# A change to a kernel

A Trainium2 kernel in raw Bass. Each change is traced through the code before it is run; then its result is given, and at the end why.

## The inputs

From the reference program:

~~~python
kernel_name = 'mk_adj_resnorm_d4_adj_64_3a7f29'
~~~

The reference program's inputs, by name, type and shape:

~~~text
x: float32 [3327, 64]
adj: float32 [3327, 3327]
L0_gnn_W: float32 [2, 128, 64]
L1_gnn_t: float32 [1]
L2_gnn_weight: float32 [64, 64]
L2_gnn_bias: float32 [64]
L3_gnn_W: float32 [64, 64]
L3_gnn_Theta: float32 [64, 64]
L3_gnn_Wq: float32 [64, 64]
L3_gnn_bq: float32 [64]
L3_gnn_Wv: float32 [64, 64]
L3_gnn_bv: float32 [64]
~~~

## The kernel

This version passes the check below. Parts that the changes do not touch are left out, as marked.

~~~python
from contextlib import ExitStack
import concourse.bass as bass
import numpy as np
from concourse import mybir
F32 = mybir.dt.float32
BF16 = mybir.dt.bfloat16
I16 = mybir.dt.int16
I8 = mybir.dt.int8
ALU = mybir.AluOpType
ACT = mybir.ActivationFunctionType
X = mybir.AxisListType.X
RMAX = bass.bass_isa.ReduceOp.max
RADD = bass.bass_isa.ReduceOp.add
N = 3327
D = 64
P = 128
NB = (N + P - 1) // P
NP = NB * P
HALF = NP // 2
HB = NB // 2
RING = 4
EARLY_RING = 8
BANK = 512
# ... lines 24 to 31 stand in the diff
HUGE = 1e30
NEIGHBOURS = 100
DECAY_SHIFT = 27
MARK = 1 << 14
THETA0, THETA_MAX, LAM = 0.000244, 0.0003, 0.1
EARLY_WEIGHTS = ["w0_agg", "w0_self", "w1_agg", "w1_self", "decay_w"]
# ... lines 38 to 41 left out
BASE = {}
_n = 0
for _name, _count in PASSES:
    BASE[_name] = _n
# ... lines 46 to 48 left out
DESCENDING = {"hop1"}
AGGS = ["hop0", "hop1", "ode", "decay", "edge0", "down0", "up0", "edge1", "down1", "up1"]
PRODUCTS = ["att0", "cos0", "att1", "cos1"]
# ... lines 52 to 63 left out
def steps_of(name):
    return 3 * RING if name.startswith("att") else RING
def piece_place(name, k, c):
    if name.startswith("att"):
        return (4 * k + c) % 3, 3
    return ((0, 2), (1, 2), (2, 5), (0, 3))[c] if k % 2 == 0 else ((1, 3), (2, 3), (0, 3), (1, 3))[c]
# ... lines 70 to 72 left out
def build_program(nc, adj, adj_t, x_nodes, x_feat, early_weights, late_weights, rows, bq, consts, decay_consts, x_kept, out):
    ctx = ExitStack()
    with ctx:
        def sb(name, cols, dt):
            return ctx.enter_context(nc.sbuf_tensor(name, [P, cols], dt))
        def sem(name):
            return ctx.enter_context(nc.semaphore(name))
# ... lines 80 to 83 left out
        pairs = sb("pairs", 2 * NP, F32)
        prod = [pairs[:, i * NP:(i + 1) * NP] for i in range(2)]
        agg_f = pairs[:, 0:HALF]
# ... lines 87 to 96 stand in the diff
            off[0] += words
            return a
# ... lines 99 to 128 stand in the diff
        decay_bias, value_bias, query_bias = rowt[:, 0:D], rowt[:, D:2 * D], rowt[:, 2 * D:2 * D + 1]
        cst = sb("cst", 2 * P + 2 * NB, F32)
        ident, twice = cst[:, 0:P], cst[:, P:2 * P]
        real, not_real = cst[:, 2 * P:2 * P + NB], cst[:, 2 * P + NB:2 * P + 2 * NB]
        ident_b = sb("ident_b", P, BF16)
        zeros_b = sb("zeros_b", P, BF16)
        ones_b = sb("ones_b", BANK, BF16)
# ... lines 136 to 138 left out
        small = {n: sb(n, NB, F32) for n in
                 ("mean", "var", "structural", "colsum", "imp", "comp", "blocked", "norm", "rnorm",
                  "conn", "node_z", "node_e", "dv", "edeg")}
        tiny = {n: sb(n, 1, F32) for n in ("pmax", "gmax", "ngmax", "psum_", "gsum", "thr", "query_shift")}
# ... lines 143 to 149 left out
        ps = ctx.enter_context(nc.psum_tensor("ps", [P, 8 * BANK], F32))
        def bank(b, cols=BANK, at=0):
            return ps[:, b * BANK + at:b * BANK + at + cols]
        def by_half(t):
# ... lines 154 to 171 stand in the diff
        early_loaded = [sem(f"early_loaded{i}") for i in range(EARLY_RING)]
        block_done = sem("block_done")
        stat_ready = sem("stat_ready")
        const_loaded = sem("const_loaded")
        consts_made = sem("consts_made")
        consts_cast = sem("consts_cast")
        evac_act = sem("evac_act")
        evac_dve = sem("evac_dve")
# ... lines 180 to 184 left out
        dve_chain = sem("dve_chain")
# ... lines 186 to 198 left out
        kept_read = sem("kept_read")
        proj_psum = sem("proj_psum")
        proj_read = sem("proj_read")
# ... lines 202 to 223 stand in the diff
        exp_done = sem("exp_done")
        rz_done = sem("rz_done")
        rz_ready = sem("rz_ready")
        row_cut = sem("row_cut")
        pruned = sem("pruned")
# ... lines 229 to 249 left out
        block = ctx.enter_context(nc.Block())
# ... lines 251 to 270 left out
        def slot_of(name, k):
            return place_of(name, k)[0]
        @block.sync
        def _(sp):
            sp.dma_start(xw[:, :], x_nodes).then_inc(const_loaded, 16)
            sp.dma_start(xt, x_feat).then_inc(const_loaded, 16)
            sp.dma_start(cst[:, :], consts).then_inc(const_loaded, 16)
            sp.dma_start(early_wt, early_weights).then_inc(const_loaded, 16)
# ... lines 279 to 285 stand in the diff
                def load(k, i):
                    n = BASE[name] + k
                    row = i * (-ring * P) + (NB - 1 - k) * P if down_rows else i * (ring * P) + k * P
                    row = row if isinstance(row, int) else sp.snap(row)
                    used = n + 1 + EARLY_RING - ring
                    sp.wait_ge(block_done, EARLY_RING + EARLY if name == "edge0" and k < 2 else i * ring + used)
                    slot, loaded, _ = place_of(name, k)
                    if quarter is None:
                        src, dst = source[bass.ds(row, P), :], slot[:, :]
                    else:
                        src = source[bass.ds(row, P), :].rearrange("p (h n) -> p h n", h=2)
                        src = src[:, :, quarter * QUART:(quarter + 1) * QUART]
                        dst = slot[:, 0:2 * QUART].rearrange("p (h n) -> p h n", h=2)
# ... lines 299 to 313 left out
            for it in range(2):
# ... lines 315 to 323 left out
                if it == 1:
                    sp.wait_ge(down_ready, 2)
                    sp.dma_start(xw[:, :], x_kept).then_inc(kept, 16)
                stream(f"up{it}", adj_t)
            sp.wait_ge(out_ready, 1)
            sp.dma_start(out, blocks3(cur[:, :])[:, :, :]).then_inc(stored, 16)
            sp.wait_ge(stored, 16)
        @block.gpsimd
        def _(pool):
            pool.memset(zeros_b[:, :], 0.0).then_inc(consts_made, 1)
            pool.memset(ones_b[:, :], 1.0).then_inc(consts_made, 1)
# ... lines 335 to 345 stand in the diff
                    pool.wait_ge(block_done, i * ring + (BASE[name] + k + EARLY_RING - 1))
                    at = i * (-ring * D) + (NB - 1 - k) * D if name in DESCENDING else i * (ring * D) + k * D
                    pool.tensor_copy(stat[:, k % 2 * D:(k % 2 + 1) * D], source[:, bass.ds(at, D)])\
                        .then_inc(stat_ready, 1)
                each_block(pool, copy, ring)
            def feed_decay(q):
                def copy(k, i):
                    pool.wait_ge(decay_used, i * EARLY_RING + (q * NB + k + 3))
                    at = i * (-EARLY_RING * 3 * D) + (NB - 1 - k) * 3 * D
                    pool.tensor_copy(stat3[k % 2], support3[:, bass.ds(at, 3 * D)]).then_inc(stat_ready, 1)
# ... lines 356 to 370 left out
            pool.wait_ge(support_ready, 1)
            feed_decay(0)
            feed_decay(1)
# ... lines 374 to 390 stand in the diff
                feed(f"down{it}", cur)
                pool.wait_ge(up_ready, it + 1)
                feed(f"up{it}", cur)
        @block.tensor
        def _(pe):
            pe.sem_inc(block_done, EARLY_RING)
            pe.sem_inc(piece_read, 5)
# ... lines 398 to 405 left out
            def mm(o, l, r, start=True, stop=True):
                return pe.matmul(o, l, r, start=start, stop=stop, skip_group_check=True)
            def aggregate(name, pruned_base=None, between=None):
                ring = ring_of(name)
                def step(k, i):
                    if pruned_base is None:
                        slot = landed(pe, name, k, i)
                    else:
                        slot = slot_of(name, k)
                        pe.wait_ge(pruned, i * ring + (pruned_base + k + 1))
                    pe.wait_ge(stat_ready, i * ring + (stats_before[name] + k + 1))
                    s = stat[:, k % 2 * D:(k % 2 + 1) * D]
                    for o, w in HALF_CHUNKS:
                        for h in range(2):
                            last = mm(ps[h * D:(h + 1) * D, o:o + w], s, slot[:, h * HALF + o:h * HALF + o + w],
                                      start=k == 0)
                    last.then_inc(block_done, 1)
# ... lines 423 to 429 stand in the diff
                with pe.Fori(0, (NB - first) // ring) as i:
                    for k in range(first, first + ring):
                        step(k, i)
            def fold(e, right, first=4, also=None):
                pe.wait_ge(evac_act, e + 1)
                pe.wait_ge(evac_dve, e + 1)
                return to_nodes(agg_f, right, first, also)
            def to_nodes(left, right, first, also=None):
                for b in range(HB):
                    o = ps[:, first * BANK + b * P:first * BANK + (b + 1) * P]
                    last = mm(o, left[:, b * P:(b + 1) * P], right, stop=also is None)
                    if also is not None:
                        last = mm(o, xt[:, b * P:(b + 1) * P], also, start=False)
                return last
            def to_features(source, first):
                for b in range(HB):
                    for h in range(2):
                        last = mm(ps[h * D:(h + 1) * D, first * BANK + b * P:first * BANK + (b + 1) * P],
                                  source[:, (h * HB + b) * D:(h * HB + b + 1) * D], ident)
                return last
            def on_both_partition_halves(left, right, h, first):
# ... lines 451 to 462 stand in the diff
            aggregate("hop0")
            fold(0, W["w0_agg"], also=W["w0_self"]).then_inc(folded, 1)
            features_round(1)
# ... lines 466 to 475 left out
            for q in range(2):
# ... lines 477 to 490 left out
                def step(k, i, last_block=False, q=q, marks=marks, own_bits=own_bits):
                    dw = decay[k % 2].bitcast(BF16)
                    for c, (o, w) in enumerate(QUART_CHUNKS):
# ... lines 494 to 502 left out
                        for part in range(3):
                            for s in range(2):
                                last = mm(ps[s * D:(s + 1) * D, (4 + 2 * q + c) * BANK:(4 + 2 * q + c) * BANK + w],
                                          stat3[k % 2][:, part * D:(part + 1) * D],
                                          dw[:, s * QUART + o:s * QUART + o + w], start=False)
                    last.then_inc(decay_used, 1)
# ... lines 509 to 514 left out
                with pe.Fori(0, NB // EARLY_RING) as i:
                    for k in range(EARLY_RING):
                        step(k, i)
# ... lines 518 to 549 stand in the diff
                        w = min(w, N - o)
# ... lines 551 to 592 stand in the diff
                                        ident)
                last.then_inc(colsum_t, 1)
            for it in range(2):
# ... lines 596 to 600 left out
                def between(k, it=it):
                    if k == 1:
                        on_both_partition_halves(W["query_w"], xt, 0, 4).then_inc(query_half, 1)
                    elif k == 5:
                        pe.wait_ge(query_f32, 2 * it + 1)
                        on_both_partition_halves(W["query_w"], xt, 1, 4).then_inc(query_half, 1)
# ... lines 607 to 645 stand in the diff
                pe.wait_ge(up_ready, it + 1)
                def turn(k, i, c, it=it):
                    o, w = HALF_CHUNKS[c]
                    if c == 0:
                        pe.wait_ge(col_ready, i * RING + (it * NB + k + 1))
                    pe.wait_ge(up_pruned, i * (4 * RING) + (4 * (it * NB + k) + c + 1))
                    for h in range(2):
                        for t in range(0, w, P):
                            last = mm(bank(4 + 2 * (c % 2) + h, P, t),
                                      sign_cols[k % 2][:, h * HALF + o + t:h * HALF + o + t + P], ident_b[:, :])
                    last.then_inc(signs_t, 1)
# ... lines 657 to 679 left out
        def _(act):
            def evac(n_done, e):
                act.wait_ge(block_done, EARLY_RING + n_done)
                act.activation(agg_f[:, 0:2 * BANK], ps[:, 0:2 * BANK], ACT.Copy).then_inc(evac_act, 1)
# ... lines 684 to 709 left out
            for q in range(2):
                def relu(k, i, q=q):
                    act.wait_ge(decay_used, i * EARLY_RING + (q * NB + k + 3))
                    for c, (o, w) in enumerate(QUART_CHUNKS):
                        act.wait_ge(tri_done, i * (4 * EARLY_RING) + (4 * (q * NB + k) + 2 * c + 1))
                        dst = decay[k % 2].bitcast(I16)[:, o:o + w]
                        act.activation(dst, bank(c, w), ACT.Relu).then_inc(relu_act, 1)
                each_block(act, relu, EARLY_RING)
# ... lines 718 to 745 stand in the diff
                                   accum_out=rowsum[:, k % 2:k % 2 + 1]).then_inc(exp_done, 1)
                each_block(act, lambda k, i: exps(k, i, 2 * it))
                def node_exp(r):
# ... lines 749 to 767 stand in the diff
                    act.wait_ge(row_cut, i * RING + (it * NB + k + 1))
# ... lines 769 to 775 stand in the diff
                root(small["dv"][:, :], small["node_z"][:, :], deg_sq, it + 1, deg_rt)
                evac(BASE[f"up{it}"], 5 + 3 * it)
                act.wait_ge(down_ready, it + 1)
                def columns(k, i):
                    act.wait_ge(signs_t, i * (4 * RING) + (4 * (it * NB + k) + 4))
                    at = i * (RING * P) + k * P
                    dst = sign_cols[k % 2].rearrange("p (b n) -> p b n", b=NB)
                    act.activation(dst, signs3[:, :, bass.ds(at, P)], ACT.Copy).then_inc(col_ready, 1)
# ... lines 784 to 788 left out
        def _(dve):
            links = [0]
            def link(ins):
                links[0] += 1
                ins.then_inc(dve_chain, 1)
                dve.wait_ge(dve_chain, links[0])
            def evac(n_done, cols=HALF - 2 * BANK):
                dve.wait_ge(block_done, EARLY_RING + n_done)
                dve.tensor_copy(agg_f[:, 2 * BANK:HALF], ps[:, 2 * BANK:HALF]).then_inc(evac_dve, 1)
# ... lines 798 to 801 left out
            def layernorm():
# ... lines 803 to 806 left out
                for h in range(2):
                    b = slice(h * HB, (h + 1) * HB)
                    dve.tensor_tensor(s[:, b], s[:, b], per_node(mean[:, :])[:, b], ALU.subtract).then_inc(centred, 1)
                for h in range(2):
                    b = slice(h * HB, (h + 1) * HB)
                    dve.wait_ge(squared, 2 * lns[0] + h + 1)
                    last = dve.tensor_reduce(mean[:, b], q[:, b], axis=X, op=ALU.add)
                link(last)
                dve.tensor_scalar(mean[:, :], mean[:, :], 1.0 / D, None, ALU.mult).then_inc(ln_var, 1)
                lns[0] += 1
                dve.wait_ge(ln_sd, lns[0])
                link(dve.reciprocal(small["var"][:, :], small["var"][:, :]))
# ... lines 819 to 826 stand in the diff
            dve.wait_ge(tanh_done, 1)
            link(dve.tensor_tensor(scr_a, scr_a, xw[:, :], ALU.add))
            layernorm().then_inc(x_ready, 1)
# ... lines 830 to 854 left out
            for q in range(2):
# ... lines 856 to 863 left out
                with dve.Fori(0, NB // EARLY_RING) as i:
                    for k in range(EARLY_RING):
                        dve.wait_ge(decay_used, i * EARLY_RING + (q * NB + k + 3))
# ... lines 867 to 872 left out
            dve.tensor_copy(agg_f[:, QUART:HALF], bank(6, QUART)).then_inc(evac_dve, 1)
            dve.wait_ge(folded, 4)
            dve.wait_ge(biased, 1)
            link(dve.tensor_tensor(by_half(scr_a), node_psum(0), by_half(scr_b), ALU.add))
# ... lines 877 to 892 stand in the diff
                    landed(dve, name, k, i * (steps // RING))
# ... lines 894 to 905 stand in the diff
                g, steps = PRODUCTS.index(name), steps_of(name)
                dve.wait_ge(piece_read, i * (4 * steps) + ((g * NB + k) * 4 + 4 + 5))
                one = slice(k % 2, k % 2 + 1)
                dve.tensor_reduce(negmax[:, one], max4[:, 4 * (k % 2):4 * (k % 2) + 4], axis=X, op=ALU.max, negate=True)\
                    .then_inc(negmax_ready, 1)
                if name.startswith("att"):
                    dve.memset(gates[:, 8 + k % 2:9 + k % 2], 0.0).then_inc(block_done, 1)
            def product_pass(name, scale, finish=None):
# ... lines 914 to 916 left out
                def block(k, i):
                    product_piece(name, k, i, 0)
                    if finish is not None:
                        scale(k - 1, i)
                    product_piece(name, k, i, 1)
                    if finish is None:
                        scale(k - 1, i)
                    product_piece(name, k, i, 2)
                    product_piece(name, k, i, 3)
                    product_max(name, k, i)
                    if finish is not None:
                        finish(k - 1, i)
# ... lines 929 to 939 left out
            def column_sums(g, dst):
                dve.wait_ge(colsum_t, g + 1)
                for h, rows_, cols, at in ((0, (0, 4), 3, 0), (1, (0, 2), 3, 12), (1, (2, 4), 4, 18)):
                    v = bank(6 + h).rearrange("p (s r z) -> p r s z", r=4, z=32)[:, rows_[0]:rows_[1], 0:cols, 0]
                    o = dst[:, at:at + (rows_[1] - rows_[0]) * cols].rearrange("p (r s) -> p r s", s=cols)
                    last = dve.tensor_copy(o, v)
                return last
            def node_softmax(r, threshold, dst):
                dve.tensor_reduce(tiny["pmax"][:, :], small["node_z"][:, :], axis=X, op=ALU.max).then_inc(part_max, 1)
                dve.wait_ge(all_max, r + 1)
                dve.tensor_scalar(tiny["ngmax"][:, :], tiny["gmax"][:, :], -1.0, None, ALU.mult).then_inc(soft_bias, 1)
                dve.wait_ge(all_sum, r + 1)
                link(dve.tensor_scalar(tiny["thr"][:, :], tiny["gsum"][:, :], threshold, None, ALU.mult))
                link(dve.tensor_scalar(dst, small["node_e"][:, :], tiny["thr"][:, :], None, ALU.is_ge))
            for it in range(2):
# ... lines 955 to 961 stand in the diff
                dve.tensor_copy(by_half(xw[:, :]), node_psum(4)).then_inc(proj_read, 1)
                dve.wait_ge(proj_read, it + 1)
                link(dve.tensor_tensor(scr_b, xw[:, :], xw[:, :], ALU.mult))
                link(dve.tensor_reduce(S["imp"], blocks3(scr_b), axis=X, op=ALU.add))
                dve.tensor_scalar(S["imp"], S["imp"], 1e-16, None, ALU.max).then_inc(struct_sq, 1)
# ... lines 967 to 980 stand in the diff
                    dve.wait_ge(rz_done, i * steps + (it * NB + k + 1))
# ... lines 982 to 993 stand in the diff
                link(dve.tensor_scalar(S["imp"], S["structural"], 0.5, None, ALU.mult))
                link(dve.scalar_tensor_tensor(out=S["imp"], in0=S["colsum"], scalar=0.5 / N, in1=S["imp"],
                                              op0=ALU.mult, op1=ALU.add))
                link(dve.tensor_tensor(S["imp"], S["imp"], real, ALU.mult))
# ... lines 998 to 1020 stand in the diff
                    at = bass.ds(i * RING + k, 1)
                    dve.scalar_tensor_tensor(out=cut[:, one], in0=rowsum[:, one], scalar=th_edge,
                                             in1=S["blocked"][:, at], op0=ALU.mult, op1=ALU.add).then_inc(row_cut, 1)
                def prune(k, i):
                    one = slice(k % 2, k % 2 + 1)
                    at = bass.ds(i * RING + k, 1)
                    slot = slot_of(f"cos{it}", k)
                    dve.wait_ge(row_cut, i * RING + (it * NB + k + 1))
                    dve.scalar_tensor_tensor(out=slot[:, 0:N], in0=prod[k % 2][:, 0:N], scalar=cut[:, one],
                                             in1=slot[:, 0:N], op0=ALU.is_ge, op1=ALU.mult,
                                             accum_out=S["conn"][:, at]).then_inc(pruned, 1)
# ... lines 1032 to 1086 left out
def kernel(x, adj, L0_gnn_W, L1_gnn_t, L2_gnn_weight, L2_gnn_bias, L3_gnn_W, L3_gnn_Theta, L3_gnn_Wq, L3_gnn_bq,
# ... lines 1088 to 1092 left out
    def nodes(a):
        return np.ascontiguousarray(a.reshape(NB, P, -1).transpose(1, 0, 2).reshape(P, -1))
    x, adj = f(x), f(adj)
    xp = np.zeros((NP, D), np.float32)
# ... lines 1097 to 1102 stand in the diff
        t = np.zeros((P, P), np.float32)
        t[:D, :D] = t[D:, D:] = m
        return t
    early = np.concatenate([twice_diagonal(m) for m in
                            (w0[0, :D], w0[0, D:], w0[1, :D], w0[1, D:], f(L2_gnn_weight))], 1)
    late = np.concatenate([twice_diagonal(m) for m in (f(L3_gnn_W), f(L3_gnn_Theta), f(L3_gnn_Wv))]
                          + [np.tile(f(L3_gnn_Wq), (2, 2))], 1)
# ... lines 1110 to 1112 left out
    twice = np.tile(np.eye(D, dtype=np.float32), (2, 2))
    real = np.ones((P, NB), np.float32)
    real[N - (NB - 1) * P:, NB - 1] = 0
    consts = np.concatenate([eye, twice, real, np.where(real > 0, 0, -HUGE).astype(np.float32)], 1)
# ... lines 1117 to 1123 stand in the diff
    args = [nc.dram_tensor(n, a.shape, F32, kind="ExternalInput").ap() for n, a in arrays.items()]
    kept = nc.dram_tensor("x_kept", (P, NB * D), F32, kind="Internal").ap()
    out = nc.dram_tensor("out", (P, NB, D), F32, kind="ExternalOutput").ap()
# ... lines 1127 to 1130 left out
~~~

## The check

Each version is built for the chip and then run in the instruction-level simulator with its race detector on. The run must end, and the outputs must be finite and agree with the reference within bounds. A version can fail by a data race, a semaphore race, a deadlock, NaN or inf, wrong values, a read of memory that it has not written, or a refusal by the build. The simulator fills memory that was never written with NaN and refuses most reads of bytes that still belong to an earlier tile.

## Change 1, to the kernel above

~~~diff
--- before.py
+++ after.py
@@ -24,8 +24,7 @@
 HALF_CHUNKS = [(o, min(BANK, HALF - o)) for o in range(0, HALF, BANK)]
 QUART = HALF // 2
 QUART_CHUNKS = [(o, min(BANK, QUART - o)) for o in range(0, QUART, BANK)]
-PIECE = NP // 4
-PIECES = [(o, min(PIECE, NP - o)) for o in range(0, NP, PIECE)]
+PIECE = HALF // 4
 ROW_CHUNKS = [(3 * P * c, 3 * P) for c in range(6)] + [(18 * P, 4 * P), (22 * P, 4 * P)]
 LO, HI = slice(0, D), slice(D, P)
 LN_EPS = 1e-5
@@ -87,10 +86,9 @@
         col_rows = pairs[:, HALF:HALF + 2 * BANK]
         xw = sb("xw", NB * D, F32)
         cur = sb("cur", NB * D, F32)
-        right12 = sb("right12", NP, BF16)
-        right21 = sb("right21", NP, BF16)
-        right31 = sb("right31", NP, BF16)
-        cos13 = cur[:, :].bitcast(BF16)
+        hats = sb("hats", NP + HALF, F32)
+        hat_left, hat_right = hats[:, 0:NP], hats[:, NP:NP + HALF]
+        early_b, late_b, decay_b = (hats[:, i * HALF:(i + 1) * HALF].bitcast(BF16) for i in range(3))
         off = [0]
         def work(words):
             a = arena[:, off[0]:off[0] + words]
@@ -99,30 +97,22 @@
         xt = work(HALF)
         scr_a = work(NB * D)
         scr_b = work(NB * D)
-        full = work(NP)
-        rest = work(NP)
-        part1 = work(NP // 2).bitcast(BF16)
-        part2 = work(NP // 2).bitcast(BF16)
-        part3 = work(NP // 2).bitcast(BF16)
-        query12 = work(NP // 2).bitcast(BF16)
-        query13 = work(NP // 2).bitcast(BF16)
+        query = work(NP)
+        edge_right = work(HALF)
+        diagonals = work(HALF).bitcast(BF16)
         assert off[0] <= NB * NP // 4
         early_slots = slots + [arena[:, NB * NP // 4 - i * NP:NB * NP // 4 - (i - 1) * NP]
                                for i in range(1, EARLY_RING - RING + 1)]
-        hat12, hat21 = (full[:, i * NP // 2:(i + 1) * NP // 2].bitcast(BF16) for i in range(2))
-        hat31, hat13 = (rest[:, i * NP // 2:(i + 1) * NP // 2].bitcast(BF16) for i in range(2))
-        diagonals = part1
-        mask_row = part2
-        support3 = full.bitcast(BF16)[:, 0:NB * 3 * D]
+        support3 = query.bitcast(BF16)[:, 0:NB * 3 * D]
         nbr = [pairs[:, HALF + i * QUART:HALF + (i + 1) * QUART].bitcast(BF16) for i in range(4)]
         decay = [pairs[:, HALF + (4 + i) * QUART:HALF + (5 + i) * QUART] for i in range(2)]
-        tri = right31[:, 0:P]
-        rest_tri = right31[:, P:2 * P]
-        start_bits = right31[:, 2 * P:3 * P]
-        stat3 = [right31[:, (3 + 2 * i) * P:(3 + 2 * i) * P + 3 * D] for i in range(2)]
-        sign_cols = [right12[:, :], right21[:, :]]
+        tri = decay_b[:, 0:P]
+        rest_tri = decay_b[:, P:2 * P]
+        start_bits = decay_b[:, 2 * P:3 * P]
+        stat3 = [decay_b[:, (3 + 2 * i) * P:(3 + 2 * i) * P + 3 * D] for i in range(2)]
+        sign_cols = [early_b, late_b]
         wt = sb("wt", len(LATE_WEIGHTS) * P, F32)
-        early_wt = right12[:, :].bitcast(F32)[:, 0:len(EARLY_WEIGHTS) * P]
+        early_wt = hats[:, 0:len(EARLY_WEIGHTS) * P]
         W = {n: t[:, i * P:(i + 1) * P] for names, t in ((EARLY_WEIGHTS, early_wt), (LATE_WEIGHTS, wt))
              for i, n in enumerate(names)}
         rowt = sb("rowt", 2 * D + 1, F32)
@@ -154,18 +144,16 @@
             return t.rearrange("p (h b d) -> p h b d", h=2, d=D)
         def node_psum(first):
             return ps[:, first * BANK:first * BANK + NB * D].rearrange("p (b h d) -> p h b d", h=2, d=D)
-        def halves_psum():
-            return ps[:, :].rearrange("p (h n) -> p h n", h=2)[:, :, 0:HALF]
-        def two(t):
-            return t.rearrange("p (h n) -> p h n", h=2)
         def per_node(t):
             return t.unsqueeze(2).to_broadcast([P, NB, D])
         def per_node4(t):
             return t.rearrange("p (h b) -> p h b", h=2).unsqueeze(3).to_broadcast([P, 2, HB, D])
         def per_feature4(t):
             return t.unsqueeze(1).unsqueeze(1).to_broadcast([P, 2, HB, D])
-        def stacked(t):
-            return t.rearrange("p (b c d) -> p b c d", c=2, d=D)
+        def pieces3(t, c):
+            return t[:, 0:NP].rearrange("p (h n) -> p h n", h=2)[:, :, c * PIECE:(c + 1) * PIECE]
+        def pieces_psum(buf):
+            return ps[:, 2 * buf * BANK:2 * (buf + 1) * BANK].rearrange("p (h n) -> p h n", h=2)[:, :, 0:PIECE]
         def blocks3(t):
             return t.rearrange("p (b d) -> p b d", d=D)
         slot_loaded = [sem(f"slot_loaded{i}") for i in range(RING)]
@@ -202,22 +190,15 @@
         struct_sq = sem("struct_sq")
         struct_done = sem("struct_done")
         query_f32 = sem("query_f32")
-        parts = sem("parts")
-        cut_act = sem("cut_act")
-        stack_act = sem("stack_act")
-        cut_ready = sem("cut_ready")
-        pool_chain = sem("pool_chain")
-        hat_parts = sem("hat_parts")
-        turned = sem("turned")
-        turned_dve = sem("turned_dve")
-        turned_act = sem("turned_act")
+        shift_ready = sem("shift_ready")
+        hat_ready = sem("hat_ready")
+        hat_psum = sem("hat_psum")
+        hat_copied = sem("hat_copied")
         diagonal_ready = sem("diagonal_ready")
         mask_psum = sem("mask_psum")
-        mask_ready = sem("mask_ready")
         right_ready = sem("right_ready")
         query_half = sem("query_half")
         value_psum = sem("value_psum")
-        dup_psum = sem("dup_psum")
         piece_ready = sem("piece_ready")
         piece_read = sem("piece_read")
         negmax_ready = sem("negmax_ready")
@@ -279,7 +260,7 @@
             sp.dma_start(wt[:, :], late_weights).then_inc(const_loaded, 16)
             sp.dma_start(rowt[:, 0:2 * D], rows).then_inc(const_loaded, 16)
             sp.dma_start(rowt[:, 2 * D:2 * D + 1], bq).then_inc(const_loaded, 16)
-            sp.dma_start(full[:, 0:2 * P], decay_consts).then_inc(const_loaded, 16)
+            sp.dma_start(query[:, 0:2 * P], decay_consts).then_inc(const_loaded, 16)
             def stream(name, source, quarter=None):
                 ring = ring_of(name)
                 down_rows = quarter is not None or name in DESCENDING
@@ -335,11 +316,6 @@
             pool.memset(ones32[:, :], 1.0).then_inc(consts_made, 1)
             pool.memset(start_bits, -float(MARK - NEIGHBOURS * P) / P).then_inc(consts_made, 1)
             pool.memset(eps_t[:, :], LN_EPS).then_inc(consts_made, 1)
-            steps = [0]
-            def linked(ins):
-                steps[0] += 1
-                ins.then_inc(pool_chain, 1)
-                pool.wait_ge(pool_chain, steps[0])
             def feed(name, source):
                 ring = ring_of(name)
                 def copy(k, i):
@@ -374,17 +350,6 @@
             for it in range(2):
                 pool.wait_ge(value_ready, it + 1)
                 feed(f"edge{it}", scr_a)
-                pool.wait_ge(cut_ready, 2 * it + 2)
-                hat = blocks3(scr_a)
-                p1, p2, p3 = stacked(hat12)[:, :, 0], stacked(hat12)[:, :, 1], stacked(hat31)[:, :, 0]
-                linked(pool.tensor_tensor(hat, blocks3(cur[:, :]), per_node(small["rnorm"][:, :]), ALU.mult))
-                linked(pool.tensor_copy(p1, hat))
-                linked(pool.tensor_tensor(hat, hat, p1, ALU.subtract))
-                linked(pool.tensor_copy(p2, hat))
-                linked(pool.tensor_tensor(p3, hat, p2, ALU.subtract))
-                for dst, part, src in ((hat21, 0, p2), (hat21, 1, p1), (hat31, 1, p1), (hat13, 0, p1), (hat13, 1, p3)):
-                    last = pool.tensor_copy(stacked(dst)[:, :, part], src)
-                last.then_inc(hat_parts, 1)
                 node_softmax(2 * it)
                 node_softmax(2 * it + 1)
                 pool.wait_ge(down_ready, it + 1)
@@ -423,7 +388,7 @@
                 if between is None:
                     each_block(pe, step, ring)
                     return
-                first = 10
+                first = 22
                 for k in range(first):
                     step(k, 0)
                     between(k)
@@ -451,12 +416,6 @@
                 for o, w in HALF_CHUNKS:
                     last = mm(bank(first, w, o), left[h * D:(h + 1) * D, :], right[h * D:(h + 1) * D, o:o + w])
                 return last
-            def to_stack(source, half, first):
-                dst = ps[:, first * BANK:(first + 2) * BANK].bitcast(BF16)
-                for b in range(HB):
-                    at = (half * HB + b) * P
-                    last = pe.transpose(dst[:, b * P:(b + 1) * P], source[:, at:at + P], ident_b[:, :])
-                last.then_inc(turned, 1)
             def features_round(r):
                 pe.wait_ge(x_ready, r)
                 to_features(cur[:, :], 0).then_inc(xt_psum, 1)
@@ -518,32 +477,26 @@
                 step(NB - 2, 0)
                 step(NB - 1, 0, last_block=True)
             fold(3, ident, first=0).then_inc(folded, 1)
-            def product(name, left12, left13, before_sums=None, after_sums=None):
-                it = PRODUCTS.index(name) // 2
-                steps = steps_of(name)
+            def product(name, left, right):
                 g = PRODUCTS.index(name)
-                sums = name.startswith("att")
+                it, sums = g // 2, name.startswith("att")
                 for b in (6, 7):
                     mm(bank(b), zeros_b[:, :], ones_b[:, :])
-                def piece(k, i, c):
-                    at = i * (steps * P) + k * P
-                    o, w = PIECES[c]
+                def piece(k, c):
                     buf, ago = piece_place(name, k, c)
                     if not sums and k == 0:
                         pe.wait_ge(right_ready, 2 * it + c // 2 + 1)
-                    pe.wait_ge(piece_read, i * (steps * 4) + ((g * NB + k) * 4 + c + 1 - ago + 5))
-                    for n, (left, right) in enumerate(((left12, right12), (left12, right21), (left13, right31))):
-                        for s in range(0, w, BANK):
-                            v = min(BANK, w - s)
-                            last = mm(bank(2 * buf, v, s), left[:, bass.ds(at, P)], right[:, o + s:o + s + v],
-                                      start=n == 0)
+                    pe.wait_ge(piece_read, (g * NB + k) * 4 + c + 1 - ago + 5)
+                    for h, side in enumerate((LO, HI)):
+                        last = mm(bank(2 * buf + h, PIECE), left[side, k * P:(k + 1) * P],
+                                  right[side, c * PIECE:(c + 1) * PIECE])
                     last.then_inc(piece_ready, 1)
-                def columns(k, i):
+                def columns(k):
                     if sums:
-                        pe.wait_ge(rz_ready, i * steps + (g // 2 * NB + k + 1))
+                        pe.wait_ge(rz_ready, it * NB + k + 1)
                         moving, s = prod[k % 2], rz32[:, k % 2 * 32:(k % 2 + 1) * 32]
                     else:
-                        pe.wait_ge(pruned, i * RING + (g // 2 * 2 * NB + k + 1))
+                        pe.wait_ge(pruned, it * 2 * NB + k + 1)
                         moving, s = slot_of(name, k), ones32[:, :]
                     for c, (o, w) in enumerate(ROW_CHUNKS):
                         r = c % 4
@@ -551,42 +504,31 @@
                         last = mm(ps[32 * r:32 * r + 32, (6 + c // 4) * BANK:(6 + c // 4) * BANK + w], s,
                                   moving[:, o:o + w], start=False)
                     last.then_inc(product_free if sums else block_done, 1)
-                    return last
                 for k in range(2):
                     for c in range(4):
-                        piece(k, 0, c)
+                        piece(k, c)
                 if sums:
-                    with pe.Fori(0, NB // steps) as i:
-                        for k in range(2, 2 + steps):
-                            piece(k, i, 0)
-                            columns(k - 2, i)
-                            piece(k, i, 1)
-                            piece(k, i, 2)
-                            piece(k, i, 3)
+                    for k in range(2, NB):
+                        piece(k, 0)
+                        columns(k - 2)
+                        piece(k, 1)
+                        piece(k, 2)
+                        piece(k, 3)
                 else:
-                    def block(k, i, last_block=False):
-                        piece(k, i, 3)
-                        if not last_block:
-                            piece(k + 1, i, 0)
-                            piece(k + 1, i, 1)
-                        columns(k - 2, i)
-                        if not last_block:
-                            piece(k + 1, i, 2)
                     for c in range(3):
-                        piece(2, 0, c)
-                    with pe.Fori(0, NB // RING - 1) as i:
-                        for k in range(2, 2 + RING):
-                            block(k, i)
-                    for k in range(NB - RING, NB):
-                        block(k, 0, last_block=k == NB - 1)
-                columns(NB - 2, 0)
-                if before_sums is not None:
-                    pe.wait_ge(piece_read, (g + 1) * NB * 4 + 5)
-                    before_sums()
-                columns(NB - 1, 0)
+                        piece(2, c)
+                    for k in range(2, NB):
+                        piece(k, 3)
+                        if k + 1 < NB:
+                            piece(k + 1, 0)
+                            piece(k + 1, 1)
+                        columns(k - 2)
+                        if k + 1 < NB:
+                            piece(k + 1, 2)
+                columns(NB - 2)
+                columns(NB - 1)
+                pe.wait_ge(piece_read, (g + 1) * NB * 4 + 5)
                 mm(bank(5, 1), zeros_b[:, :], ones_b[:, 0:1]).then_inc(colsum_psum, 1)
-                if after_sums is not None:
-                    after_sums()
                 pe.wait_ge(colsum_sbuf, g + 1)
                 for t in range(8):
                     last = pe.transpose(ps[:, 6 * BANK + t * P:6 * BANK + (t + 1) * P], col_rows[:, t * P:(t + 1) * P],
@@ -607,39 +549,28 @@
                     elif k == 9:
                         pe.wait_ge(query_f32, 2 * it + 2)
                         to_nodes(xt, W["hyper_w"], 4).then_inc(proj_psum, 1)
+                    elif k == 13:
+                        pe.wait_ge(proj_read, it + 1)
+                        pe.wait_ge(hat_ready, it + 1)
+                        to_features(scr_b, 4).then_inc(hat_psum, 1)
+                    elif k == 16:
+                        pe.wait_ge(hat_copied, 3 * it + 1)
+                        on_both_partition_halves(twice, hat_right, 0, 4).then_inc(hat_psum, 1)
+                    elif k == 19:
+                        pe.wait_ge(hat_copied, 3 * it + 2)
+                        on_both_partition_halves(twice, hat_right, 1, 4).then_inc(hat_psum, 1)
                 aggregate(f"edge{it}", between=between)
                 pe.wait_ge(evac_act, 5 + 3 * it)
                 pe.wait_ge(evac_dve, 5 + 3 * it)
-                pe.wait_ge(proj_read, it + 1)
+                pe.wait_ge(hat_copied, 3 * it + 3)
+                product(f"att{it}", query, edge_right)
+                pe.wait_ge(diagonal_ready, it + 1)
                 for h in range(2):
-                    last = on_both_partition_halves(twice, agg_f, h, 4 * h)
-                last.then_inc(dup_psum, 1)
-                pe.wait_ge(cut_ready, 2 * it + 2)
-                def first_stack(it=it):
-                    pe.wait_ge(hat_parts, it + 1)
-                    to_stack(hat12, 0, 0)
-                    to_stack(hat12, 1, 2)
-                def second_stack(it=it):
-                    to_stack(hat21, 0, 4)
-                    pe.wait_ge(turned_dve, 4 * it + 1)
-                    to_stack(hat21, 1, 0)
-                product(f"att{it}", query12, query13, first_stack, second_stack)
-                pe.wait_ge(turned_dve, 4 * it + 2)
-                to_stack(hat31, 0, 2)
-                pe.wait_ge(turned_act, 4 * it + 1)
-                to_stack(hat31, 1, 4)
-                pe.wait_ge(turned_act, 4 * it + 2)
-                to_stack(hat13, 0, 0)
-                pe.wait_ge(turned_act, 4 * it + 3)
-                to_stack(hat13, 1, 2)
-                for h, (first, taken, n) in enumerate(((4, turned_act, 4), (0, turned_dve, 4))):
-                    pe.wait_ge(diagonal_ready, 2 * it + h + 1)
-                    pe.wait_ge(taken, 4 * it + n)
                     for o, w in HALF_CHUNKS:
-                        last = mm(bank(first, w, o), ones_b[:, 0:P], diagonals[:, h * HALF + o:h * HALF + o + w])
-                    last.then_inc(mask_psum, 1)
-                pe.wait_ge(mask_ready, 2 * it + 2)
-                product(f"cos{it}", right12, cos13)
+                        last = mm(ps[h * D:(h + 1) * D, o:o + w], ones_b[:, 0:D],
+                                  diagonals[:, h * HALF + o:h * HALF + o + w])
+                last.then_inc(mask_psum, 1)
+                product(f"cos{it}", hat_left, hat_right)
                 aggregate(f"down{it}", pruned_base=(2 * it + 1) * NB)
                 fold(5 + 3 * it, ident).then_inc(folded, 1)
                 name = f"up{it}"
@@ -718,28 +649,20 @@
             act.wait_ge(decay_used, 4 + 2 * NB)
             act.activation(agg_f[:, 0:QUART], bank(4, QUART), ACT.Copy).then_inc(evac_act, 1)
             layernorm_root()
-            def first_parts(n, stacks):
-                act.wait_ge(cut_act, n)
-                for dst, side in stacks:
-                    last = act.activation(dst[side, :], part1[side, :], ACT.Copy)
-                last.then_inc(stack_act, 1)
             for it in range(2):
                 features(2 + it)
-                act.wait_ge(parts, it + 1)
+                act.wait_ge(shift_ready, it + 1)
                 for h in range(2):
                     act.wait_ge(query_half, 2 * it + h + 1)
-                    act.activation(full[:, h * HALF:(h + 1) * HALF], bank(4, HALF), ACT.Identity,
+                    act.activation(query[:, h * HALF:(h + 1) * HALF], bank(4, HALF), ACT.Identity,
                                    bias=tiny["query_shift"][:, :], scale=D ** -0.5).then_inc(query_f32, 1)
-                act.wait_ge(query_f32, 2 * it + 2)
-                act.activation(part1, full, ACT.Copy).then_inc(cut_act, 1)
-                first_parts(2 * it + 1, ((query12, LO), (query13, LO)))
                 root(small["structural"][:, :], small["imp"][:, :], struct_sq, it + 1, struct_done)
                 root(small["norm"][:, :], small["rnorm"][:, :], norm_sq, it + 1, norm_rt)
-                evac(BASE[f"att{it}"], 4 + 3 * it)
-                act.wait_ge(dup_psum, it + 1)
-                act.wait_ge(cut_ready, 2 * it + 1)
-                act.activation(two(part1), halves_psum(), ACT.Copy).then_inc(cut_act, 1)
-                first_parts(2 * it + 2, ((right12, LO), (right21, HI), (right31, HI)))
+                for n, dst in enumerate((hat_right, hat_left[:, 0:HALF], hat_left[:, HALF:NP])):
+                    act.wait_ge(hat_psum, 3 * it + n + 1)
+                    act.activation(dst, bank(4, HALF), ACT.Copy).then_inc(hat_copied, 1)
+                act.wait_ge(block_done, EARLY_RING + BASE[f"att{it}"])
+                act.activation(edge_right[:, 0:2 * BANK], ps[:, 0:2 * BANK], ACT.Copy).then_inc(evac_act, 1)
                 def exps(k, i, g):
                     act.wait_ge(negmax_ready, i * RING + (g * NB + k + 1))
                     act.activation(prod[k % 2][:, 0:N], prod[k % 2][:, 0:N], ACT.Exp, bias=negmax[:, k % 2:k % 2 + 1],
@@ -749,19 +672,7 @@
                     act.wait_ge(soft_bias, r + 1)
                     act.activation(small["node_e"][:, :], small["node_z"][:, :], ACT.Exp, bias=tiny["ngmax"][:, :],
                                    accum_out=tiny["psum_"][:, :]).then_inc(part_sum, 1)
-                def take(dst, h, first, n):
-                    act.wait_ge(turned, 8 * it + n)
-                    act.activation(dst[:, h * HALF:(h + 1) * HALF], ps[:, first * BANK:(first + 2) * BANK].bitcast(BF16)
-                                   [:, 0:HALF], ACT.Copy).then_inc(turned_act, 1)
-                take(right21, 0, 4, 3)
-                take(right21, 1, 0, 4)
-                take(right31, 0, 2, 5)
                 node_exp(2 * it)
-                take(right31, 1, 4, 6)
-                for h in range(2):
-                    act.wait_ge(mask_psum, 2 * it + h + 1)
-                    act.activation(mask_row[:, h * HALF:(h + 1) * HALF], bank(4 - 4 * h, HALF), ACT.Copy)\
-                        .then_inc(mask_ready, 1)
                 def exp_and_sign(k, i):
                     g = 2 * it + 1
                     exps(k, i, g)
@@ -769,7 +680,6 @@
                     at = i * (RING * NP) + k * NP
                     act.activation(signs[:, bass.ds(at, N)], prod[k % 2][:, 0:N], ACT.Sign,
                                    bias=cut[:, k % 2:k % 2 + 1], scale=-1.0).then_inc(product_free, 1)
-                act.wait_ge(turned, 8 * it + 8)
                 act.wait_ge(right_ready, 2 * it + 2)
                 each_block(act, exp_and_sign)
                 node_exp(2 * it + 1)
@@ -819,8 +729,8 @@
                 return dve.tensor_tensor(blocks3(cur[:, :]), s, per_node(small["var"][:, :]), ALU.mult)
             dve.wait_ge(const_loaded, 8 * 16)
             dve.tensor_copy(ident_b[:, :], ident).then_inc(consts_cast, 1)
-            dve.tensor_copy(tri, full[:, 0:P]).then_inc(consts_cast, 1)
-            dve.tensor_copy(rest_tri, full[:, P:2 * P]).then_inc(consts_cast, 1)
+            dve.tensor_copy(tri, query[:, 0:P]).then_inc(consts_cast, 1)
+            dve.tensor_copy(rest_tri, query[:, P:2 * P]).then_inc(consts_cast, 1)
             evac(BASE["hop1"])
             features(0)
             evac(BASE["ode"])
@@ -877,16 +787,6 @@
             link(layernorm())
             dve.tensor_scalar(cur[:, (NB - 1) * D:NB * D], cur[:, (NB - 1) * D:NB * D], real[:, NB - 1:NB], None,
                               ALU.mult).then_inc(x_ready, 1)
-            def cut_parts(source, as_halves, stacks, n):
-                dve.wait_ge(cut_act, n)
-                shape = two if as_halves else (lambda t: t)
-                link(dve.tensor_tensor(shape(rest), source, shape(part1), ALU.subtract))
-                link(dve.tensor_copy(part2, rest))
-                link(dve.tensor_tensor(part3, rest, part2, ALU.subtract))
-                dve.wait_ge(stack_act, n)
-                for dst, side, src in stacks:
-                    last = dve.tensor_copy(dst[side, :], src[side, :])
-                last.then_inc(cut_ready, 1)
             def product_piece(name, k, i, c):
                 g, steps = PRODUCTS.index(name), steps_of(name)
                 if c == 0:
@@ -894,12 +794,10 @@
                     dve.wait_ge(product_free, i * steps + (g * NB + k + 1))
                     if name.startswith("cos") and k >= 2:
                         dve.wait_ge(pruned, i * steps + ((g - 1) * NB + k - 1))
-                o, w = PIECES[c]
-                w = min(w, N - o)
                 dve.wait_ge(piece_ready, i * (4 * steps) + ((g * NB + k) * 4 + c + 1))
                 dve.memset(gates[:, 4 * (k % 2) + c:4 * (k % 2) + c + 1], 0.0)
-                dve.tensor_tensor_reduce(out=prod[k % 2][:, o:o + w], in0=bank(2 * piece_place(name, k, c)[0], w),
-                                         in1=slot_of(name, k)[:, o:o + w], scale=1.0, scalar=-3.0e38, op0=ALU.mult,
+                dve.tensor_tensor_reduce(out=pieces3(prod[k % 2], c), in0=pieces_psum(piece_place(name, k, c)[0]),
+                                         in1=pieces3(slot_of(name, k), c), scale=1.0, scalar=-3.0e38, op0=ALU.mult,
                                          op1=ALU.max, accum_out=max4[:, 4 * (k % 2) + c:4 * (k % 2) + c + 1])\
                     .then_inc(piece_read, 1)
             def product_max(name, k, i):
@@ -955,7 +853,7 @@
                 th_comp, th_edge, th_node = thresholds(it)
                 S = {n: t[:, :] for n, t in small.items()}
                 features(2 + it)
-                dve.tensor_scalar(tiny["query_shift"][:, :], query_bias, D ** -0.5, None, ALU.mult).then_inc(parts, 1)
+                dve.tensor_scalar(tiny["query_shift"][:, :], query_bias, D ** -0.5, None, ALU.mult).then_inc(shift_ready, 1)
                 dve.wait_ge(value_psum, it + 1)
                 dve.tensor_tensor(by_half(scr_a), node_psum(0), per_feature4(value_bias), ALU.add).then_inc(value_ready, 1)
                 dve.wait_ge(proj_psum, it + 1)
@@ -967,14 +865,13 @@
                 link(dve.tensor_tensor(scr_b, cur[:, :], cur[:, :], ALU.mult))
                 link(dve.tensor_reduce(S["rnorm"], blocks3(scr_b), axis=X, op=ALU.add))
                 dve.tensor_scalar(S["rnorm"], S["rnorm"], 1e-16, None, ALU.max).then_inc(norm_sq, 1)
-                cut_parts(full, False, ((query12, HI, part2), (query13, HI, part3)), 2 * it + 1)
                 dve.wait_ge(norm_rt, it + 1)
                 link(dve.tensor_scalar(S["rnorm"], S["norm"], 1e-8, None, ALU.max))
                 link(dve.reciprocal(S["rnorm"], S["rnorm"]))
-                evac(BASE[f"att{it}"])
-                dve.wait_ge(dup_psum, it + 1)
-                cut_parts(halves_psum(), True, ((right12, HI, part2), (right21, LO, part2), (right31, LO, part3)),
-                          2 * it + 2)
+                dve.tensor_tensor(blocks3(scr_b), blocks3(cur[:, :]), per_node(S["rnorm"]), ALU.mult)\
+                    .then_inc(hat_ready, 1)
+                dve.wait_ge(block_done, EARLY_RING + BASE[f"att{it}"])
+                dve.tensor_copy(edge_right[:, 2 * BANK:HALF], ps[:, 2 * BANK:HALF]).then_inc(evac_dve, 1)
                 def weigh(k, i, steps=steps_of(f"att{it}")):
                     dve.wait_ge(exp_done, i * steps + (2 * it * NB + k + 1))
                     dve.reciprocal(row_rz[:, k % 2:k % 2 + 1], rowsum[:, k % 2:k % 2 + 1]).then_inc(rz_done, 1)
@@ -982,12 +879,6 @@
                     dve.tensor_scalar(rz32[:, k % 2 * 32:(k % 2 + 1) * 32], ones32[:, :], row_rz[:, k % 2:k % 2 + 1],
                                       real[:, bass.ds(i * steps + k, 1)], ALU.mult, ALU.mult).then_inc(rz_ready, 1)
                 product_pass(f"att{it}", weigh)
-                def take(dst, h, first, n):
-                    dve.wait_ge(turned, 8 * it + n)
-                    dve.tensor_copy(dst[:, h * HALF:(h + 1) * HALF],
-                                    ps[:, first * BANK:(first + 2) * BANK].bitcast(BF16)[:, 0:HALF]).then_inc(turned_dve, 1)
-                take(right12, 0, 0, 1)
-                take(right12, 1, 2, 2)
                 column_rows(2 * it)
                 link(column_sums(2 * it, S["colsum"]))
                 dve.wait_ge(struct_done, it + 1)
@@ -998,23 +889,17 @@
                 link(dve.tensor_tensor(S["node_z"], S["imp"], not_real, ALU.add))
                 node_softmax(2 * it, th_comp, S["comp"])
                 link(dve.tensor_scalar(S["blocked"], S["comp"], -HUGE, HUGE, ALU.mult, ALU.add))
-                for h in range(2):
-                    nodes_ = diagonals[:, h * HALF:(h + 1) * HALF].rearrange("p (b n) -> p b n", n=P)
-                    dve.tensor_tensor(nodes_, ident_b[:, :].unsqueeze(1).to_broadcast([P, HB, P]),
-                                      S["comp"][:, h * HB:(h + 1) * HB].unsqueeze(2).to_broadcast([P, HB, P]), ALU.mult)\
-                        .then_inc(diagonal_ready, 1)
+                dve.tensor_tensor(diagonals.rearrange("p (b n) -> p b n", n=P),
+                                  ident_b[:, :].unsqueeze(1).to_broadcast([P, NB, P]),
+                                  S["comp"].unsqueeze(2).to_broadcast([P, NB, P]), ALU.mult).then_inc(diagonal_ready, 1)
+                dve.wait_ge(mask_psum, it + 1)
+                part = slice(0, 2 * PIECE)
+                dve.tensor_tensor(hat_right[:, part], ps[:, part], hat_right[:, part], ALU.mult).then_inc(right_ready, 1)
+                part = slice(2 * PIECE, HALF)
+                link(dve.tensor_tensor(hat_right[:, part], ps[:, part], hat_right[:, part], ALU.mult))
+                dve.tensor_copy(hat_right[HI, HALF - 1:HALF], hat_right[HI, HALF - 2:HALF - 1]).then_inc(right_ready, 1)
                 if it == 0:
                     dve.wait_ge(kept_read, 1)
-                take(cos13, 0, 0, 7)
-                take(cos13, 1, 2, 8)
-                dve.wait_ge(turned_act, 4 * it + 4)
-                dve.wait_ge(turned_dve, 4 * it + 4)
-                for h in range(2):
-                    dve.wait_ge(mask_ready, 2 * it + h + 1)
-                    part = slice(h * HALF, (h + 1) * HALF)
-                    for stack in (right12, right21, right31):
-                        last = dve.tensor_tensor(stack[:, part], stack[:, part], mask_row[:, part], ALU.mult)
-                    last.then_inc(right_ready, 1)
                 def cut_of(k, i):
                     dve.wait_ge(exp_done, i * RING + ((2 * it + 1) * NB + k + 1))
                     one = slice(k % 2, k % 2 + 1)
@@ -1097,6 +982,8 @@
     xp[:N] = x
     ap = np.zeros((NP, NP), np.float32)
     ap[:N, :N] = adj
+    ap_t = np.ascontiguousarray(ap.T)
+    ap[:N, N] = adj[:, N - 1]
     x_feat = np.ascontiguousarray(xp.T.reshape(D, 2, HALF).transpose(1, 0, 2).reshape(P, HALF))
     w0 = f(L0_gnn_W)
     def twice_diagonal(m):
@@ -1117,7 +1004,7 @@
     later = np.tri(P, P, -1, dtype=np.float32)
     tri = -P * later + MARK * eye
     decay_consts = np.concatenate([tri, -P - tri], 1)
-    arrays = {"adj": ap, "adj_t": np.ascontiguousarray(ap.T), "x_nodes": nodes(xp), "x_feat": x_feat,
+    arrays = {"adj": ap, "adj_t": ap_t, "x_nodes": nodes(xp), "x_feat": x_feat,
               "early_weights": early, "late_weights": late, "rows": rows, "bq": bq, "consts": consts, "decay_consts": decay_consts}
     arrays = {n: np.ascontiguousarray(a) for n, a in arrays.items()}
     nc = bacc.Bacc("TRN2", target_bir_lowering=False, num_devices=1)
~~~

### Trace

1. Diff, in order.
 - Constants: `PIECE = HALF // 4`, `PIECES` gone. With N=3327: NB=26, NP=3328, HALF=1664, QUART=832, PIECE=416.
 - Buffers: `right12/21/31` become `hats`; `hat_left`, `hat_right`, and bf16 views `early_b`, `late_b`, `decay_b`. The arena gets `query`, `edge_right`, `diagonals`.
 - Helpers: `pieces3`, `pieces_psum` replace `halves_psum`, `two`, `stacked`.
 - Semaphores: `shift_ready`, `hat_ready`, `hat_psum`, `hat_copied` in; the cut, stack and turn family and `mask_ready` out.
 - sync: constants land in `query`. gpsimd: the hat splitting is removed.
 - tensor: `first = 22`; `to_stack` removed; `product` is fp32, K=64 per half, unrolled; `between` gains k = 13, 16, 19; the mask goes to banks 0-3.
 - scalar: copies into `hat_right`/`hat_left`, `edge_right`; stack copies gone.
 - vector: `hat_ready`, `edge_right`, one `diagonals` write, a two-part mask multiply, pad-column copy.
 - host: `ap_t` made first, then `ap[:N, N] = adj[:, N - 1]`.

2. Space. Old: 3 * NP bf16 = 3 * 6656 = 19968 bytes per partition. New: (3328+1664) * 4 = 19968. No growth. The arena work area takes 7 * 1664 = 11648 words of 21632, inside the assert.

3. Aliases. `early_slots` start at word 21632 - 13312 = 8320. `query` spans 4992-8320, so `support3` (4992 bf16 = 2496 words) is clear of them. `edge_right` (8320-9984) and `diagonals` (9984-11648) lie under the last early slot. They are first written after `act.wait_ge(block_done, EARLY_RING + BASE[f"att{it}"])` and later, past every early block. `decay_b` is `hat_right`; its decay contents are read by TensorE before edge0, and the first copy into `hat_right` waits on `hat_psum`, raised by a later TensorE matmul. The Trainium skill's tensor engine page states that MATMULs start and complete in program order, so this closes.

4. Edge loop. The prefix is k=0..21, then `Fori(0, 4 // 4)` runs k=22..25. 22 % 4 = 2 and 10 % 4 = 2, so slot phase is kept if the edge ring is RING (`ring_of` is left out).

5. Could the added waits in `between` deadlock? k=9 raises `proj_psum`; vector reads bank 4 on, raises `proj_read`, then `norm_sq`; scalar roots it; vector raises `hat_ready`. k=13 waits for both. Scalar has already passed both `query_half` waits and both roots when it waits `hat_psum`. k=16 waits `hat_copied` 3it+1, so `hat_right` is written and banks 4-7 are read; k=19 waits 3it+2. Before att, 3it+3 is met. No cycle.

6. Product operands. `left[side, k*P:(k+1)*P]` and `right[side, ...]` use partitions 0-63 or 64-127 together. The two row tiles write `bank(2 * buf + h, PIECE)`, different banks, 416 columns, within a bank. `twice` duplicates each half's 64 features over both partition halves, so `hat_left` has every node in LO and HI. `pieces_psum(buf)` reads columns 0:416 of both banks, matching `pieces3(..., c)`. Vector has one PSUM input here. Legal.

7. Pad column. Pieces now include column 3327, formerly cut by `w = min(w, N - o)`. Does it spoil the row maximum? The host gives `adj` column N the values of column N-1, and `hat_right[HI, HALF - 1:HALF]` is copied from its neighbour, so the cosine maximum is unchanged. For att a finite value merely shifts the softmax; exp and its sum stop at N. Row N of `adj` stays zero, so pad contributes nothing as a source. The first column sum is multiplied by `real`. What the cos column sum of the pad does lies in lines left out.

8. Signs. `signs` appears to overlay the arena (its declaration is left out). cos operands are in `hats`, so they survive. `query`, `edge_right` and `diagonals` are read by matmuls that precede `mask_psum`, and scalar waits `right_ready` 2it+2 before signing. Closed.

9. Does leaving `hat_left` unmasked alter the result? Old code masked the left operand too. Now `blocked` is HUGE where comp is 0, so `cut` is HUGE and `is_ge` prunes the whole row. Kept rows are the same.

10. Mask hand-over. TensorE writes the mask with `mm(ps[h * D:(h + 1) * D, o:o + w], ones_b[:, 0:D], ...)` for offsets 0, 512, 1024, 1536: banks 0-3, both partition halves. Vector then does:
 - `part = slice(0, 2 * PIECE)`: reads `ps[:, 0:832]`, raises `right_ready` to 2it+1.
 - `part = slice(2 * PIECE, HALF)`: reads `ps[:, 832:1664]`, i.e. the end of bank 1, all of bank 2 and 128 columns of bank 3.
 - the pad copy raises 2it+2.

11. What may TensorE write after only 2it+1? In `piece` the cos wait is `right_ready, 2 * it + c // 2 + 1`: c=0 and c=1 both need 2it+1; only c=2 needs 2it+2. For it=0, k=0, c=0: `piece_place` gives buf 0, ago 2, so banks 0 and 1 columns 0:416, which are `ps` columns 0:416 and 512:928. Columns 832:928 are still to be read by the second multiply. For c=1: buf 1, banks 2 and 3, columns 1024:1440 and 1536:1952, also inside the second multiply's read range.

12. Does `piece_read` hold TensorE back? cos0 has g=1, NB*4=104. c=0 waits 104+1-2+5 = 108; c=1 waits 104+2-2+5 = 109. The initial `pe.sem_inc(piece_read, 5)` plus 104 att pieces gives 109 already. Both pass without any mask read. The zero matmuls on banks 6 and 7 wait for nothing from the mask. Between `mask_psum` and these pieces no other TensorE wait is printed.

13. Does vector order make the first increment cover the second read? The increment is on the first multiply, and the second is issued after it. A semaphore on an instruction says nothing about its successor, which takes 832 elements to stream. So vector's second read and TensorE's writes into banks 1, 2 and 3 are unordered. The Trainium skill's PSUM page adds that a TensorE write with a VectorE read of the same bank and quadrant is a collision even at disjoint columns; here the bytes overlap too.

14. Ranking. The unordered pair in cos0 exists on every schedule: no wait chain joins the second mask read to pieces 0 and 1 of block 0. Overwritten mask values would be a consequence of it, not a separate earlier fault. Nothing earlier was found to refuse, hang or misread. The forecast is a data race on PSUM at the start of the first cosine product.

Verdict before the run: it fails with a data race (chance of passing: 4 in 100).

### Result

The version failed with a data race.

~~~text
PsumBankConflict: PSUM bank conflict (core 0): PE WRITE(ps) and the earlier DVE READ(ps) both use PSUM bank 1, partitions 0-31, and nothing orders them: the earlier instruction is DVE instruction #652 and engine PE is only synchronized with DVE instructions through #651.
Prior Instruction I-8632 : DVE TensorTensor out=[dt.float32@hats_set+4160:[[4992, 128], [1, 832]]] in=[dt.float32@ps_set+832:[[4096, 128], [1, 832]], dt.float32@hats_set+4160:[[4992, 128], [1, 832]]] op=AluOpType.mult  update:S[dve_chain]++1
Current Instruction I-4141 :  PE Matmult out=[dt.float32@ps_set+512:[[4096, 128], [1, 416]]] in=[dt.float32@hats_set+322816:[[4992, 64], [1, 416]], dt.float32@hats_set+319488:[[4992, 64], [1, 128]]] start_tensor_calc=True stop_tensor_calc=True tile_size=(64, 128) tile_position=(64, 0)  update:S[piece_ready]++1
~~~

## Trying a fix

Steps 10 to 13 already found this. I-8632, DVE #652, is the second mask multiply reading ps+832. I-4141 is block 0, piece 0, h=1, writing 416 columns at ps+512 in bank 1. The wait for 2it+1 covers only #651, so piece 0 must wait for 2it+2.

~~~diff
--- before.py
+++ after.py
@@ -485,6 +485,6 @@
                 def piece(k, c):
                     buf, ago = piece_place(name, k, c)
-                    if not sums and k == 0:
-                        pe.wait_ge(right_ready, 2 * it + c // 2 + 1)
+                    if not sums and k == 0 and c == 0:
+                        pe.wait_ge(right_ready, 2 * it + 2)
                     pe.wait_ge(piece_read, (g * NB + k) * 4 + c + 1 - ago + 5)
                     for h, side in enumerate((LO, HI)):
~~~

The pad copy raises right_ready to 2it+2 after the link has waited for the second multiply, so every mask read precedes piece 0, and pieces 1 to 3 follow in TensorE order. VectorE needs nothing from TensorE between mask_psum and that copy, so no cycle arises, and no count changes. The remaining risk is a later fault hidden by the stop in cos0, for instance in left-out code that uses the pad column. Chance of passing: 87 in 100.

The patched version passed the check.

The run confirms the cure in the simulator; the patched version was not run on a chip. With the split at `2 * PIECE`, piece 0 has to follow the second multiply. What goes is the staged hand-over: pieces 0 and 1 also wait for the pad copy, which neither needs. No other printed place needs mending.

## Why change 1 failed

`right_ready` has to release PSUM banks as well as operands, so a stage of it may free a bank only after the last read of that bank. Before the change it guarded operands in SBUF alone. Scalar copied the mask out of PSUM into `mask_row`, and TensorE waited for `mask_ready` 2it+2 ahead of the cosine product.

A chip is exposed too: the Trainium skill's PSUM page says a TensorE write and a VectorE read of one bank and quadrant at once raise `PSUM_COLLISION` with wrong reads. Whether they meet in time is not run.

The trace in hindsight. Steps 10 to 13 decided it: the second multiply's range, the 2it+1 wait, and `piece_read` already at 109. Step 11 errs in two details that leave the forecast standing: c=3 waits for 2it+2 as c=2 does, and of 1536:1952 only 1536:1664 lies in the second multiply's read range. Step 9's remark that the old code masked the left operand holds for `right12` only, since `cos13` was not masked. The race in banks 2 and 3 from c=1, also named in step 11, is not in the message; the patched version lacks it, since c=1 follows the wait for 2it+2 at c=0 in TensorE order. The pass settles, for the simulator only, the doubts left on unprinted lines: the edge ring in step 4, the pad's column sum in step 7 and the overlay of `signs` in step 8.

To carry over. When a PSUM read is split into several instructions and a semaphore releases its banks in stages, check that every writer waits for the last read of each bank it writes, on the quadrants it writes. A split inside a bank, as at column 832 here, is safe when the writer waits for both reads, as in the patched version.
